# A change to a kernel

A Trainium2 kernel in raw Bass. Each change is traced through the code before it is run; then its result is given, and at the end why.

## The inputs

From the reference program:

~~~python
kernel_name = 'mk_gnn_preln_d1_gnn_r8_57709c'
_drawn_inputs = setup_inputs
def setup_inputs(seed: int=0):
    np.random.seed(seed)
    _w = jnp.asarray
    def _rec_inputs():
        import jax
        import jax.numpy as jnp
        _gk = jax.random.key(seed)
        x = -0.0003713 + 1 * jax.random.normal(jax.random.fold_in(_gk, 1), (12500, 128), jnp.float32)
        src = jax.random.randint(jax.random.fold_in(_gk, 2), (200000,), 0, 12500, jnp.int32)
        dst = jax.random.randint(jax.random.fold_in(_gk, 3), (200000,), 0, 12500, jnp.int32)
        _o = jnp.argsort(dst, stable=True)
        src = src[_o]
        dst = dst[_o]
        return (x, src, dst)
    x, src, dst = _rec_inputs()
    def _L0_gnn_setup():
        import jax, jax.numpy as jnp
        import numpy as np
        N, E, D, H = (12500, 75000, 128, 512)
        key = jax.random.key(seed)
        ks = jax.random.split(key, 9)
        s = 0.05
        return {'z': jax.random.normal(ks[0], (N, D), dtype=jnp.float32), 'edge_index': jax.random.randint(ks[1], (2, E), 0, N, dtype=jnp.int64), 'Wg': jax.random.normal(ks[2], (D, D), dtype=jnp.float32) * s, 'Ws': jax.random.normal(ks[3], (D, D), dtype=jnp.float32) * s, 'bg': jnp.zeros((D,), dtype=jnp.float32), 'W1': jax.random.normal(ks[4], (D, H), dtype=jnp.float32) * s, 'b1': jnp.zeros((H,), dtype=jnp.float32), 'W2': jax.random.normal(ks[5], (H, H), dtype=jnp.float32) * s, 'b2': jnp.zeros((H,), dtype=jnp.float32), 'W3': jax.random.normal(ks[6], (H, D), dtype=jnp.float32) * s, 'b3': jnp.zeros((D,), dtype=jnp.float32)}
    _L0_gnn_all = _L0_gnn_setup()
    _L0_gnn_in = {k: v for k, v in _L0_gnn_all.items() if k in ('Wg', 'Ws', 'bg', 'W1', 'b1', 'W2', 'b2', 'W3', 'b3')}
    del _L0_gnn_all
    return {'x': x, 'src': src, 'dst': dst, 'L0_gnn_Wg': _L0_gnn_in['Wg'], 'L0_gnn_Ws': _L0_gnn_in['Ws'], 'L0_gnn_bg': _L0_gnn_in['bg'], 'L0_gnn_W1': _L0_gnn_in['W1'], 'L0_gnn_b1': _L0_gnn_in['b1'], 'L0_gnn_W2': _L0_gnn_in['W2'], 'L0_gnn_b2': _L0_gnn_in['b2'], 'L0_gnn_W3': _L0_gnn_in['W3'], 'L0_gnn_b3': _L0_gnn_in['b3']}
def setup_inputs(seed=0):
    import zlib
    import numpy as np
    out = dict(_drawn_inputs(seed))
    spreads = {'L0_gnn_bg': (0.0, 0.1),
     'L0_gnn_b1': (0.0, 0.1),
     'L0_gnn_b2': (0.0, 0.1),
     'L0_gnn_b3': (0.0, 0.1)}
    factors = {}
    for name, (base, spread) in spreads.items():
        noise = np.random.default_rng([zlib.crc32(name.encode()), seed]).standard_normal(out[name].shape)
        drawn = base * np.exp(spread * noise) if base else spread * noise
        out[name] = jnp.asarray(drawn.astype(out[name].dtype))
    for name, factor in factors.items():
        out[name] = (out[name] * factor).astype(out[name].dtype)
    return out
~~~

## The kernel

This version passes the check below. Parts that the changes do not touch are left out, as marked.

~~~python
from contextlib import ExitStack
import numpy as np
import concourse.bass as bass
from concourse import mybir
ALU = mybir.AluOpType
ACT = mybir.ActivationFunctionType
AX = mybir.AxisListType
F32 = mybir.dt.float32
F16 = mybir.dt.float16
I32 = mybir.dt.int32
P = 128
ROWS = 16
GT = 8
GPI = 4
AHEAD = 2
RAWG = 6
BLK = 256
SPAN = 1024
SCALE = 1024.0
EPS = 1e-5
def at(eng, sem, value):
    if not isinstance(value, int) or value > 0:
        eng.wait_ge(sem, value)
def wait_alone(eng, sem, value, passed):
    eng.wait_ge(sem, value)
    eng.sem_inc(passed)
def gnn_program(nc, x, src, dst, Wg, Ws, bg, W1, b1, W2, b2, W3, b3, out):
    N, D = x.shape
    E = src.shape[0]
    H = W1.shape[1]
    HC = H // P
    NT = BLK // P
    TILES = -(-E // P)
    GROUPS = -(-TILES // GT)
    TURNS = -(-(GROUPS + AHEAD) // GPI)
    BLOCKS = -(-N // BLK)
    CHUNK = P * ROWS
    CHUNKS = N // CHUNK
    REST = N - CHUNKS * CHUNK
    RP, RR = REST // 2, 2
    TC = CHUNKS + 1
    IC = -(-TILES // P)
    FULLQ = (E // P) - (IC - 1) * P
    ODD = E % P
    TB = -(-IC // 4)
    RAWT = RAWG * GT
    assert D == P and TURNS == BLOCKS + 1 and REST and REST % 2 == 0 and ODD and TILES > RAWT + GPI * GT
    assert IC * P >= (GROUPS + 1) * GT
    assert RAWG == 2 * GPI - AHEAD and AHEAD % 2 == 0 and REST <= 2 * P and CHUNKS >= 3
    def tiles_in(g):
        return min(GT, TILES - g * GT) if isinstance(g, int) else GT
    def group(u, r):
        g = GPI * u + r - AHEAD
        return None if isinstance(g, int) and not 0 <= g < GROUPS else g
    with ExitStack() as ctx:
        def sb(name, shape, dt):
            return ctx.enter_context(nc.sbuf_tensor(name, shape, dt))
        def sem(name):
            return ctx.enter_context(nc.semaphore(name))
        table = nc.dram_tensor("h_table", (N, 2 * D), F16, kind="Internal").ap()
        wg = sb("wg", [P, D], F32)
        ws = sb("ws", [P, D], F32)
        w1 = sb("w1", [P, H], F32)
        w2 = sb("w2", [P, HC, H], F32)
        w3 = sb("w3", [P, HC, D], F32)
        bgc = sb("bgc", [P, 1], F32)
        b1c = sb("b1c", [P, HC], F32)
        b2c = sb("b2c", [P, HC], F32)
        b3r = sb("b3r", [1, D], F32)
# ... lines 70 to 92 left out
        verdict = sb("verdict", [1, 1], F32)
        general = sb("general", [1, 1], I32)
        xin = sb("xin", [P, CHUNKS * ROWS + RR, D], F32)
        raw = sb("raw", [P, RAWG, GT, D], F32)
        hval = sb("hval", [P, 2, ROWS, D], F32)
        pair = sb("pair", [P, 2, ROWS, 2 * D], F16)
        stats = sb("stats", [P, 2, ROWS, 6], F32)
        moments = sb("moments", [P, 2, ROWS, 2], F32)
        sdev = sb("sdev", [P, 2, ROWS], F32)
        scale = sb("scale", [P, 2, ROWS], F32)
        shift = sb("shift", [P, 2, ROWS], F32)
        onehot = sb("onehot", [P, 2, GT, P], F16)
        sums = sb("sums", [P, 2, SPAN], F32)
        tblk = sb("tblk", [P, NT, 2 * D], F16)
        xblk = sb("xblk", [P, NT, D], F32)
        h2T = dense[:, 0:HC * BLK].rearrange("p (c n) -> p c n", c=HC)
        h3T = dense[:, HC * BLK:2 * HC * BLK].rearrange("p (c n) -> p c n", c=HC)
        hownT, count, share, meanT, h1T = (dense[:, (2 * HC + k) * BLK:(2 * HC + k + 1) * BLK] for k in range(5))
        oblk = dense[:, (2 * HC + 5) * BLK:].rearrange("p (t d) -> p t d", t=NT)
        banks = ctx.enter_context(nc.psum_tensor("banks", [P, 8, 512], F32))
        seg_ps = [banks[:, b, 0:2 * P].rearrange("p (k w) -> p k w", k=2) for b in range(2)]
        own_ps = banks[:, 2, 0:BLK]
        out_ps = banks[:, 2, BLK:2 * BLK].rearrange("p (t d) -> p t d", t=NT)
        l1_ps = banks[:, 3, 0:BLK]
        l2_ps = [banks[:, 4 + c // 2, (c % 2) * BLK:(c % 2 + 1) * BLK] for c in range(HC)]
        l3_ps = [banks[:, 6 + c // 2, (c % 2) * BLK:(c % 2 + 1) * BLK] for c in range(HC)]
# ... lines 119 to 123 left out
        weights_in = sem("weights_in")
# ... lines 125 to 152 left out
        scale_done = sem("scale_done")
        shift_ready = sem("shift_ready")
        scaled = sem("scaled")
        high_ready = sem("high_ready")
        pair_ready = sem("pair_ready")
        table_in = [sem(f"table_in{s}") for s in range(2)]
        sums_clear = sem("sums_clear")
# ... lines 160 to 162 left out
        gathered = [sem(f"gathered{s}") for s in range(GPI)]
        onehot_ready = sem("onehot_ready")
        seg_done = sem("seg_done")
        added = sem("added")
        moved = sem("moved")
        xblk_in = sem("xblk_in")
        tblk_in = sem("tblk_in")
        own_turned = sem("own_turned")
        hownT_ready = sem("hownT_ready")
        count_ready = sem("count_ready")
        share_ready = sem("share_ready")
        mean_ready = sem("mean_ready")
        l1_done = sem("l1_done")
        h1_ready = sem("h1_ready")
# ... lines 177 to 181 left out
        oblk_ready = sem("oblk_ready")
        out_in = sem("out_in")
# ... lines 184 to 189 left out
        t_chunk = table[0:CHUNKS * CHUNK, :].rearrange("(c p r) d -> c p r d", p=P, r=ROWS)
        x_rest = x[CHUNKS * CHUNK:N, :].rearrange("(p r) d -> p r d", r=RR)
        t_rest = table[CHUNKS * CHUNK:N, :].rearrange("(p r) d -> p r d", r=RR)
        def chunk_rows(c):
            if c < CHUNKS:
                return P, ROWS, xin[:, c * ROWS:(c + 1) * ROWS]
            if c == CHUNKS:
                return RP, RR, xin[:, CHUNKS * ROWS:CHUNKS * ROWS + RR]
            return P, GT, raw[:, c - TC]
        def table_whole(eng):
            for s in range(2):
                eng.wait_ge(table_in[s], 16 * ((TC + 1 - s) // 2))
        def over_turns(eng, step):
            for u in range(3):
                step(u, u - 2 if u >= 2 else None)
            with eng.Fori(3, TURNS - 1) as u:
                step(u, u - 2)
            step(TURNS - 1, TURNS - 3)
        def over_blocks(eng, step):
            step(0, 0)
            with eng.Fori(1, BLOCKS - 1) as m:
                step(m, m)
            step(BLOCKS - 1, BLOCKS - 1)
        def again_over_blocks(eng, step):
            with eng.Fori(0, BLOCKS - 1) as m:
                step(m, m + BLOCKS)
            step(BLOCKS - 1, 2 * BLOCKS - 1)
        def over_all_tiles(eng, m, step):
            step(0, m * TILES + 1)
            with eng.Fori(1, TILES - 1) as t:
                step(t, m * TILES + t + 1)
            step(TILES - 1, (m + 1) * TILES)
        def is_general(eng):
            eng.wait_ge(general_ready, 1)
            return eng.value_load(general[0:1, 0:1], min_val=0, max_val=1) > 0
        def block_rows(m):
            if isinstance(m, int) and m == BLOCKS - 1:
                left = N - m * BLK
                return [(t, min(P, left - t * P)) for t in range(NT) if left > t * P]
            return None
        block = ctx.enter_context(nc.Block())
        @block.sync
        def _(sp):
            sp.dma_start(raw_idx[:], src[0:RAWT * P].rearrange("(g p j) -> p g j", p=P, j=GT)
                         ).then_inc(raw_idx_in, 16)
            for c in range(CHUNKS):
                sp.dma_start(xin[:, c * ROWS:(c + 1) * ROWS], x_chunk[c]).then_inc(x_in[c], 16)
            sp.dma_start(xin[0:RP, CHUNKS * ROWS:CHUNKS * ROWS + RR], x_rest).then_inc(x_in[CHUNKS], 16)
            for c in range(TC):
                s = c % 2
                p, rows, _held = chunk_rows(c)
                sp.wait_ge(pair_ready, c + 1)
                sp.dma_start(t_chunk[c] if c < CHUNKS else t_rest, pair[0:p, s, 0:rows]).then_inc(table_in[s], 16)
            def dense_io(m, k):
                parts = block_rows(m) or [(0, BLK)]
                inc = 16 * NT // len(parts)
                def rows(dram, t, n):
                    if n == BLK:
                        return dram[bass.ds(m * BLK, BLK), :].rearrange("(t p) d -> p t d", t=NT)
                    return dram[m * BLK + t * P:m * BLK + t * P + n, :]
                def held(buf, t, n):
                    return buf[:] if n == BLK else buf[0:n, t]
                at(sp, oblk_ready, k)
                for t, n in parts:
                    sp.dma_start(held(tblk, t, n), rows(table, t, n)).then_inc(tblk_in, inc)
                for t, n in parts:
                    sp.dma_start(held(xblk, t, n), rows(x, t, n)).then_inc(xblk_in, inc)
                sp.wait_ge(oblk_ready, k + 1)
                for t, n in parts:
                    sp.dma_start(rows(out, t, n), held(oblk, t, n)).then_inc(out_in, inc)
            table_whole(sp)
            over_blocks(sp, dense_io)
            again = is_general(sp)
            sp.wait_ge(out_in, 16 * NT * BLOCKS)
            with sp.If(again):
                again_over_blocks(sp, dense_io)
                sp.wait_ge(out_in, 2 * 16 * NT * BLOCKS)
        @block.gpsimd
        def _(pool):
            nc.gpsimd.memset(ident[:], 0.0).then_inc(ident_zero, 1)
            pool.wait_ge(ident_zero, 1)
            nc.gpsimd.affine_select(out=ident[:], in_=ident[:], compare_op=ALU.not_equal, fill=1.0, base=0,
                                    pattern=[[-1, P]], channel_multiplier=1).then_inc(ident_ready, 1)
            nc.gpsimd.iota(iota[:], pattern=[[1, BLK]], base=0, channel_multiplier=0,
                           allow_small_or_imprecise_dtypes=True).then_inc(iota_ready, 1)
            pool.wait_ge(ident_ready, 1)
            nc.gpsimd.tensor_copy(ident16[:], ident[:]).then_inc(ident_ready, 1)
            nc.gpsimd.iota(origin[:], pattern=[[BLK, TURNS], [0, GPI]], base=-BLK, channel_multiplier=0,
                           allow_small_or_imprecise_dtypes=True).then_inc(iota_ready, 1)
            pool.wait_ge(raw_idx_in, 16)
            for g in range(RAWG):
                for j in range(GT):
                    nc.gpsimd.indirect_dma_start(
                        out=raw[:, g, j, :], out_offset=None, in_=x,
                        in_offset=bass.IndirectOffsetOnAxis(ap=raw_idx[:, g, j:j + 1], axis=0),
                    ).then_inc(raw_in[g], 16)
            table_whole(pool)
            pool.wait_ge(turned, 2 * TB)
            def gather_step(u, m):
                for r in range(GPI):
                    g = group(u, r)
                    if g is None or isinstance(g, int) and g < RAWG:
                        continue
                    wait_alone(pool, idx_ready, g - RAWG + 1, issuing)
                    for j in range(tiles_in(g)):
                        nc.gpsimd.indirect_dma_start(
                            out=msgs[:, r, j, :], out_offset=None, in_=table,
                            in_offset=bass.IndirectOffsetOnAxis(ap=idx_slot[:, r, j:j + 1], axis=0),
                        ).then_inc(gathered[r], 16)
            over_turns(pool, gather_step)
            with pool.If(is_general(pool)):
                def gather_tile(t, n):
                    wait_alone(pool, gen_idx_ready, n, issuing)
                    nc.gpsimd.indirect_dma_start(
                        out=msgs[:, 0, 0, :], out_offset=None, in_=table,
                        in_offset=bass.IndirectOffsetOnAxis(ap=idx_slot[:, 0, 0:1], axis=0),
                    ).then_inc(gen_gathered, 16)
                with pool.Fori(0, BLOCKS) as m:
                    over_all_tiles(pool, m, gather_tile)
        @block.tensor
        def _(pe):
# ... lines 311 to 323 left out
            def segment(u, r):
                g = group(u, r)
                if g is None:
                    return
                b = r % 2
                n = tiles_in(g)
                if isinstance(g, int) and g < RAWG:
                    rows = pair[:, (TC + g) % 2]
                    arrived, count_in = pair_ready, TC + g + 1
                else:
                    rows = msgs[:, r]
                    arrived, count_in = gathered[r], 16 * GT * (u - 2) + 16 * n
                at(pe, added, g - 1)
                pe.wait_ge(onehot_ready, g + 1)
                pe.wait_ge(arrived, count_in)
                for j in range(n):
                    for half in range(2):
                        nc.tensor.matmul(seg_ps[b][:, 0], rows[:, j, half * D:(half + 1) * D],
                                         onehot[:, b, j, :], start=(j == 0 and half == 0),
                                         stop=(j == n - 1 and half == 1))
                for j in range(n):
                    mm = nc.tensor.matmul(seg_ps[b][:, 1], ones16[:], onehot[:, b, j, :],
                                          start=(j == 0), stop=(j == n - 1))
                mm.then_inc(seg_done, 1)
            def turn_own(k):
                pe.wait_ge(tblk_in, 16 * NT * (k + 1))
                at(pe, hownT_ready, k)
                for t in range(NT):
                    for half in range(2):
                        mm = nc.tensor.matmul(own_ps[:, t * P:(t + 1) * P], tblk[:, t, half * D:(half + 1) * D],
                                              ident16[:], start=(half == 0), stop=(half == 1))
                mm.then_inc(own_turned, 1)
            def layer1(k):
                pe.wait_ge(hownT_ready, k + 1)
                nc.tensor.matmul(l1_ps, ws[:], hownT[:], start=True, stop=False)
                pe.wait_ge(mean_ready, k + 1)
                nc.tensor.matmul(l1_ps, wg[:], meanT[:], start=False, stop=True).then_inc(l1_done, 1)
            def layer2(k):
                pe.wait_ge(h1_ready, k + 1)
                for c in range(HC):
                    mm = nc.tensor.matmul(l2_ps[c], w1[:, c * P:(c + 1) * P], h1T[:], start=True, stop=True)
                    if c % 2:
                        mm.then_inc(l2_done, 1)
            def layer3(k):
                pe.wait_ge(h2_ready, HC * (k + 1))
                for c in range(HC):
                    for q in range(HC):
                        mm = nc.tensor.matmul(l3_ps[c], w2[:, q, c * P:(c + 1) * P], h2T[:, q],
                                              start=(q == 0), stop=(q == HC - 1))
                    if c % 2:
                        mm.then_inc(l3_done, 1)
            def layer4(k):
                at(pe, oblk_ready, k)
                for t in range(NT):
                    nc.tensor.matmul(out_ps[:, t], ones32[:], b3r[:], start=True, stop=False)
                    if t == 0:
                        pe.wait_ge(h3_ready, HC * (k + 1))
                    for q in range(HC):
                        mm = nc.tensor.matmul(out_ps[:, t], h3T[:, q, t * P:(t + 1) * P], w3[:, q],
                                              start=False, stop=(q == HC - 1))
                mm.then_inc(l4_done, 1)
# ... lines 385 to 401 left out
                layer3(k)
                layer4(k)
            def step(u, m):
                segment(u, 0)
                if m is not None:
                    turn_own(m)
                segment(u, 1)
                if m is not None:
                    layer1(m)
                segment(u, 2)
                if m is not None:
                    layer2(m)
                segment(u, 3)
                if m is not None:
                    layer3(m)
                    layer4(m)
                if isinstance(u, int) and u == 1:
                    pe.wait_ge(weights_in, 16 * 9)
                    pe.wait_ge(worst_ready, 1)
                    nc.tensor.matmul(excess_ps, worst[:], ident[:], start=True, stop=True
                                     ).then_inc(excess_turned, 1)
                    pe.wait_ge(general_ready, 1)
            pe.wait_ge(dst_turned, TB)
            pe.wait_ge(ident_ready, 2)
            over_turns(pe, step)
            dense_block(BLOCKS - 1, BLOCKS - 1)
# ... lines 428 to 434 left out
        def _(act):
            act.dma_start(raw_dst[:], dst[0:RAWT * P].rearrange("(g p j) -> p g j", p=P, j=GT)
                          ).then_inc(raw_dst_in, 16)
            for k, (a, s) in enumerate(((src, src_in), (dst, dst_in))):
                act.dma_start(stage[:, k, 0:IC - 1, :],
                              a[0:(IC - 1) * P * P].rearrange("(c q e) -> q c e", q=P, e=P)).then_inc(s, 16)
                act.wait_ge(stage_padded, k + 1)
                act.dma_start(stage[0:FULLQ, k, IC - 1, :],
                              a[(IC - 1) * P * P:E - ODD].rearrange("(q e) -> q e", e=P)).then_inc(s, 16)
                act.dma_start(stage[FULLQ:FULLQ + 1, k, IC - 1, 0:ODD],
                              a[E - ODD:E].rearrange("(q e) -> q e", q=1)).then_inc(s, 16)
            def load_weights():
                for to, frm in ((wg[:], Wg), (ws[:], Ws), (w1[:], W1),
                                (w2[:], W2.rearrange("(k p) n -> p k n", p=P)),
                                (w3[:], W3.rearrange("(k p) n -> p k n", p=P)),
                                (bgc[:], bg.rearrange("(p o) -> p o", o=1)),
                                (b1c[:], b1.rearrange("(c p) -> p c", p=P)),
                                (b2c[:], b2.rearrange("(c p) -> p c", p=P)),
                                (b3r[:], b3.rearrange("(o d) -> o d", o=1))):
                    act.dma_start(to, frm, allow_slow_non_contiguous=frm is not W1).then_inc(weights_in, 16)
            def norm_sdev(c):
                s = c % 2
                p, rows, _held = chunk_rows(c)
                act.wait_ge(moments_done, c + 1)
                nc.scalar.activation(sdev[0:p, s, 0:rows], moments[0:p, s, 0:rows, 1], ACT.Sqrt,
                                     bias=eps[0:p, 0:1], scale=1 / SCALE ** 2).then_inc(sdev_ready, 1)
            def norm_scale(c):
                s = c % 2
                p, rows, held = chunk_rows(c)
                at(act, pair_ready, c - 1)
                act.wait_ge(shift_ready, c + 1)
                for r in range(rows):
                    ins = nc.scalar.activation(hval[0:p, s, r], held[0:p, r], ACT.Relu,
                                               bias=shift[0:p, s, r:r + 1], scale=scale[0:p, s, r:r + 1])
                ins.then_inc(scaled, 1)
                act.wait_ge(scaled, c + 1)
                if c - 2 >= TC:
                    act.wait_ge(seg_done, c - 2 - TC + 1)
                elif c >= 2:
                    act.wait_ge(table_in[s], 16 * (c // 2))
                nc.scalar.copy(pair[0:p, s, 0:rows, 0:D], hval[0:p, s, 0:rows]).then_inc(high_ready, 1)
            def cast_stage():
                for k, s in enumerate((src_in, dst_in)):
                    act.wait_ge(s, 48)
                    nc.scalar.copy(stagef[:, k], stage[:, k]).then_inc(stage_cast, 1)
            def take_dst():
                for q in range(TB):
                    n = min(4, IC - 4 * q)
                    act.wait_ge(turned, TB + q + 1)
                    nc.scalar.copy(dst_all[:, 4 * q * P:(4 * q + n) * P], turn_ps[TB + q][:, 0:n * P]
                                   ).then_inc(dst_turned, 1)
# ... lines 486 to 488 left out
            def take_base():
                act.wait_ge(base_spread, 1)
                nc.scalar.copy(base_all[:], base_ps).then_inc(base_ready, 1)
            act.wait_ge(consts_ready, 1)
            norm_sdev(0)
            for c in range(TC + RAWG):
                if c + 1 < TC + RAWG:
                    norm_sdev(c + 1)
                norm_scale(c)
                if c == 0:
                    load_weights()
                if c == 1:
                    cast_stage()
                if c == TC - 3:
                    take_dst()
                if c == TC - 2:
                    take_base()
            act.wait_ge(weights_in, 16 * 9)
            def dense_block(m, k):
                act.wait_ge(own_turned, k + 1)
                nc.scalar.mul(hownT[:], own_ps, 1 / SCALE).then_inc(hownT_ready, 1)
                act.wait_ge(l1_done, k + 1)
# ... lines 511 to 525 left out
        def _(dve):
            nc.vector.memset(stage[:, 0, IC - 1, :], 0).then_inc(stage_padded, 1)
            nc.vector.memset(stage[:, 1, IC - 1, :], N).then_inc(stage_padded, 1)
            nc.vector.memset(eps[:], EPS / SCALE ** 2)
            nc.vector.memset(ones32[:], 1.0)
            nc.vector.memset(ones16[:], 1.0).then_inc(consts_ready, 1)
            def norm_stats(c):
                s = c % 2
                p, rows, held = chunk_rows(c)
                if c < TC:
                    dve.wait_ge(x_in[c], 16)
                else:
                    dve.wait_ge(raw_in[c - TC], 16 * GT)
                for r in range(rows):
                    ins = nc.vector.bn_stats(stats[0:p, s, r], held[0:p, r])
                ins.then_inc(stats_done, 1)
                dve.wait_ge(stats_done, c + 1)
                for r in range(rows):
                    ins = nc.vector.bn_aggr(moments[0:p, s, r], stats[0:p, s, r])
                ins.then_inc(moments_done, 1)
            def norm_shift(c):
                s = c % 2
                p, rows, _held = chunk_rows(c)
                dve.wait_ge(sdev_ready, c + 1)
                nc.vector.reciprocal(scale[0:p, s, 0:rows], sdev[0:p, s, 0:rows]).then_inc(scale_done, 1)
                dve.wait_ge(scale_done, c + 1)
                nc.vector.scalar_tensor_tensor(out=shift[0:p, s, 0:rows], in0=moments[0:p, s, 0:rows, 0],
                                               scalar=-1.0, in1=scale[0:p, s, 0:rows],
                                               op0=ALU.mult, op1=ALU.mult).then_inc(shift_ready, 1)
            def norm_low(c):
                s = c % 2
                p, rows, _held = chunk_rows(c)
                dve.wait_ge(high_ready, c + 1)
                nc.vector.tensor_tensor(pair[0:p, s, 0:rows, D:2 * D], hval[0:p, s, 0:rows],
                                        pair[0:p, s, 0:rows, 0:D], ALU.subtract).then_inc(pair_ready, 1)
            def take_idx():
                for q in range(TB):
                    lo = 4 * q * P
                    hi = min(lo + 4 * P, IC * P)
                    dve.wait_ge(turned, q + 1)
                    nc.vector.tensor_copy(idx_all[:, lo:hi], turn_ps[q][:, 0:hi - lo]).then_inc(idx_turned, 1)
                dve.wait_ge(idx_turned, TB)
                dve.wait_ge(raw_idx_in, 16)
                nc.vector.tensor_copy(idx_all[:, 0:RAWT], raw_idx[:].rearrange("p g j -> p (g j)"))
                for g in range(RAWG, RAWG + GPI):
                    nc.vector.tensor_copy(idx_slot[:, (g + AHEAD) % GPI], idx_all[:, g * GT:(g + 1) * GT]
                                          ).then_inc(idx_ready, 1)
            def take_rel():
                dve.wait_ge(base_ready, 1)
                dve.wait_ge(iota_ready, 2)
                nc.vector.tensor_tensor(rel_all[:].rearrange("p (g j) -> p g j", j=GT),
                                        dst_all[:, 0:GROUPS * GT].rearrange("p (g j) -> p g j", j=GT),
                                        base_all[:].unsqueeze(2).to_broadcast([P, GROUPS, GT]),
                                        ALU.subtract).then_inc(rel_ready, 1)
                nc.vector.tensor_tensor(offset[:], base_all[:], origin[:, AHEAD:AHEAD + GROUPS],
                                        ALU.subtract).then_inc(rel_ready, 1)
                dve.wait_ge(rel_ready, 2)
                nc.vector.tensor_scalar(offset_row[:], offset[0:1, :], 0.0, float(SPAN - P), ALU.max, ALU.min
                                        ).then_inc(offset_ready, 1)
                dve.wait_ge(offset_ready, 1)
# ... lines 586 to 599 left out
            def settle():
                dve.wait_ge(excess_turned, 1)
                nc.vector.tensor_reduce(verdict[:], excess_ps, AX.X, ALU.max).then_inc(verdict_ready, 1)
                dve.wait_ge(verdict_ready, 1)
                nc.vector.tensor_scalar(general[:], verdict[:], 0.0, None, ALU.is_gt).then_inc(general_ready, 1)
            def make_onehot(g, b):
                nc.vector.tensor_tensor(onehot[:, b], iota[:, 0:P].unsqueeze(1).to_broadcast([P, GT, P]),
                                        rel_all[:, bass.ds(g * GT, GT)].unsqueeze(2).to_broadcast([P, GT, P]),
                                        ALU.is_equal).then_inc(onehot_ready, 1)
            def add_sums(g, b):
                first = dve.value_load(offset_row[0:1, bass.ds(g, 1)], min_val=0, max_val=SPAN - P)
                at(dve, added, g)
                dve.wait_ge(seg_done, g + 1)
                window = sums[:, :, bass.ds(first, P)]
                nc.vector.tensor_tensor(window, seg_ps[b], window, ALU.add).then_inc(added, 1)
            def fill_idx(g, r):
                nc.vector.tensor_copy(idx_slot[:, r], idx_all[:, bass.ds(g * GT, GT)]).then_inc(idx_ready, 1)
            def move_on(u):
                if not isinstance(u, int) or u > 1:
                    dve.wait_ge(mean_ready, u - 1)
                parts = SPAN // BLK
                for c in range(parts - 1):
                    nc.vector.tensor_copy(sums[:, :, c * BLK:(c + 1) * BLK], sums[:, :, (c + 1) * BLK:(c + 2) * BLK]
                                          ).then_inc(moved, 1)
                    dve.wait_ge(moved, parts * (u - 1) + c + 1)
                nc.vector.memset(sums[:, :, (parts - 1) * BLK:], 0.0).then_inc(moved, 1)
                wait_alone(dve, moved, parts * u, dve_passed)
            def mean(k, total, number):
                nc.vector.tensor_scalar(count[:], number, 1.0, SCALE, ALU.max, ALU.mult).then_inc(count_ready, 1)
                dve.wait_ge(count_ready, k + 1)
                nc.vector.reciprocal(share[:], count[:]).then_inc(share_ready, 1)
                dve.wait_ge(share_ready, k + 1)
                nc.vector.tensor_tensor(meanT[:], total, share[:], ALU.mult).then_inc(mean_ready, 1)
            def residual(k):
                dve.wait_ge(xblk_in, 16 * NT * (k + 1))
                dve.wait_ge(l4_done, k + 1)
                at(dve, out_in, 16 * NT * k)
                nc.vector.tensor_tensor(oblk[:], out_ps, xblk[:], ALU.add).then_inc(oblk_ready, 1)
            def step(u, m):
                for r in range(GPI):
                    g = group(u, r)
                    if g is None:
                        continue
                    static = isinstance(g, int)
                    if not static or g > 0:
                        add_sums(g - 1, (r - 1) % 2)
                    if static and g == 0:
                        make_onehot(0, 0)
                    if not static or g + 1 < GROUPS:
                        make_onehot(g + 1, (r + 1) % 2)
                    if not static or RAWG < g and g + GPI - 1 < GROUPS:
                        fill_idx(g + GPI - 1, (r + GPI - 1) % GPI)
                    if static and g + 1 < RAWG:
                        if g + 3 < RAWG:
                            norm_stats(TC + g + 3)
                        if g + 2 < RAWG:
                            norm_shift(TC + g + 2)
                        norm_low(TC + g + 1)
                    if r == 0:
                        dve.wait_ge(added, g)
                        if m is not None:
                            mean(m, sums[:, 0, 0:BLK], sums[:, 1, 0:BLK])
                        move_on(u)
                if isinstance(u, int) and u == 1:
                    settle()
                if m is not None:
                    residual(m)
            norm_stats(0)
            for c in range(TC):
                norm_stats(c + 1)
# ... lines 670 to 674 left out
            norm_stats(TC + 1)
            norm_shift(TC)
            norm_low(TC - 1)
            nc.vector.memset(sums[:], 0.0).then_inc(sums_clear, 1)
            take_rel()
            norm_stats(TC + 2)
            norm_shift(TC + 1)
            norm_low(TC)
            dve.wait_ge(sums_clear, 1)
            judge()
            over_turns(dve, step)
            add_sums(GROUPS - 1, (GROUPS - 1) % 2)
            dve.wait_ge(added, GROUPS)
            mean(BLOCKS - 1, sums[:, 0, 0:BLK], sums[:, 1, 0:BLK])
            residual(BLOCKS - 1)
            with dve.If(is_general(dve)):
                def spread_tile(t, n):
                    nc.vector.tensor_copy(idx_slot[:, 0, 0:1], idx_all[:, bass.ds(t, 1)]).then_inc(gen_idx_ready, 1)
                    nc.vector.tensor_scalar(onehot[:, 0, 0:NT, :].rearrange("p t w -> p (t w)"), iota[:],
                                            dst_all[:, bass.ds(t, 1)], None, ALU.is_equal
                                            ).then_inc(gen_onehot, 1)
                    wait_alone(dve, gen_seg, n, dve_passed)
# ... lines 697 to 705 left out
_INS = ['x', 'src', 'dst', 'L0_gnn_Wg', 'L0_gnn_Ws', 'L0_gnn_bg', 'L0_gnn_W1', 'L0_gnn_b1',
        'L0_gnn_W2', 'L0_gnn_b2', 'L0_gnn_W3', 'L0_gnn_b3']
def kernel(**inputs):
# ... lines 709 to 712 left out
    for name in _INS:
        a = np.ascontiguousarray(inputs[name])
        arrays[f"in_{name}_dram"] = a
        args.append(nc.dram_tensor(f"in_{name}_dram", a.shape, mybir.dt.from_np(a.dtype), kind="ExternalInput").ap())
    args.append(nc.dram_tensor("out_0_dram", tuple(inputs['x'].shape), F32, kind="ExternalOutput").ap())
# ... lines 718 to 721 left out
~~~

## The check

Each version is built for the chip and then run in the instruction-level simulator with its race detector on. The run must end, and the outputs must be finite and agree with the reference within bounds. A version can fail by a data race, a semaphore race, a deadlock, NaN or inf, wrong values, a read of memory that it has not written, or a refusal by the build. The simulator fills memory that was never written with NaN and refuses most reads of bytes that still belong to an earlier tile.

## Change 1, to the kernel above

~~~diff
--- before.py
+++ after.py
@@ -10,10 +10,12 @@
 I32 = mybir.dt.int32
 P = 128
 ROWS = 16
+DVE_ROWS = 3
 GT = 8
 GPI = 4
 AHEAD = 2
-RAWG = 6
+RAWG = 10
+OWN = 4
 BLK = 256
 SPAN = 1024
 SCALE = 1024.0
@@ -46,7 +48,7 @@
     RAWT = RAWG * GT
     assert D == P and TURNS == BLOCKS + 1 and REST and REST % 2 == 0 and ODD and TILES > RAWT + GPI * GT
     assert IC * P >= (GROUPS + 1) * GT
-    assert RAWG == 2 * GPI - AHEAD and AHEAD % 2 == 0 and REST <= 2 * P and CHUNKS >= 3
+    assert RAWG == 3 * GPI - AHEAD and AHEAD % 2 == 0 and REST <= 2 * P and CHUNKS >= 3
     def tiles_in(g):
         return min(GT, TILES - g * GT) if isinstance(g, int) else GT
     def group(u, r):
@@ -93,7 +95,7 @@
         verdict = sb("verdict", [1, 1], F32)
         general = sb("general", [1, 1], I32)
         xin = sb("xin", [P, CHUNKS * ROWS + RR, D], F32)
-        raw = sb("raw", [P, RAWG, GT, D], F32)
+        raw = sb("raw", [P, OWN, GT, D], F32)
         hval = sb("hval", [P, 2, ROWS, D], F32)
         pair = sb("pair", [P, 2, ROWS, 2 * D], F16)
         stats = sb("stats", [P, 2, ROWS, 6], F32)
@@ -105,14 +107,16 @@
         sums = sb("sums", [P, 2, SPAN], F32)
         tblk = sb("tblk", [P, NT, 2 * D], F16)
         xblk = sb("xblk", [P, NT, D], F32)
+        tlast = pair[:, 0, 0:NT]
+        xlast = hval[:, 0, 0:NT]
         h2T = dense[:, 0:HC * BLK].rearrange("p (c n) -> p c n", c=HC)
         h3T = dense[:, HC * BLK:2 * HC * BLK].rearrange("p (c n) -> p c n", c=HC)
         hownT, count, share, meanT, h1T = (dense[:, (2 * HC + k) * BLK:(2 * HC + k + 1) * BLK] for k in range(5))
         oblk = dense[:, (2 * HC + 5) * BLK:].rearrange("p (t d) -> p t d", t=NT)
         banks = ctx.enter_context(nc.psum_tensor("banks", [P, 8, 512], F32))
         seg_ps = [banks[:, b, 0:2 * P].rearrange("p (k w) -> p k w", k=2) for b in range(2)]
-        own_ps = banks[:, 2, 0:BLK]
-        out_ps = banks[:, 2, BLK:2 * BLK].rearrange("p (t d) -> p t d", t=NT)
+        own_ps = banks[:, 3, BLK:2 * BLK]
+        out_ps = banks[:, 2, 0:BLK].rearrange("p (t d) -> p t d", t=NT)
         l1_ps = banks[:, 3, 0:BLK]
         l2_ps = [banks[:, 4 + c // 2, (c % 2) * BLK:(c % 2 + 1) * BLK] for c in range(HC)]
         l3_ps = [banks[:, 6 + c // 2, (c % 2) * BLK:(c % 2 + 1) * BLK] for c in range(HC)]
@@ -167,6 +171,8 @@
         moved = sem("moved")
         xblk_in = sem("xblk_in")
         tblk_in = sem("tblk_in")
+        xlast_in = sem("xlast_in")
+        tlast_in = sem("tlast_in")
         own_turned = sem("own_turned")
         hownT_ready = sem("hownT_ready")
         count_ready = sem("count_ready")
@@ -190,12 +196,16 @@
         t_chunk = table[0:CHUNKS * CHUNK, :].rearrange("(c p r) d -> c p r d", p=P, r=ROWS)
         x_rest = x[CHUNKS * CHUNK:N, :].rearrange("(p r) d -> p r d", r=RR)
         t_rest = table[CHUNKS * CHUNK:N, :].rearrange("(p r) d -> p r d", r=RR)
+        def raw_rows(g):
+            return raw[:, g] if g < OWN else xin[:, (g - OWN) * GT:(g - OWN + 1) * GT]
         def chunk_rows(c):
             if c < CHUNKS:
                 return P, ROWS, xin[:, c * ROWS:(c + 1) * ROWS]
             if c == CHUNKS:
                 return RP, RR, xin[:, CHUNKS * ROWS:CHUNKS * ROWS + RR]
-            return P, GT, raw[:, c - TC]
+            return P, GT, raw_rows(c - TC)
+        def dve_rows(c):
+            return max(1, DVE_ROWS * chunk_rows(c)[1] // ROWS)
         def table_whole(eng):
             for s in range(2):
                 eng.wait_ge(table_in[s], 16 * ((TC + 1 - s) // 2))
@@ -227,6 +237,8 @@
                 left = N - m * BLK
                 return [(t, min(P, left - t * P)) for t in range(NT) if left > t * P]
             return None
+        def is_last(k):
+            return isinstance(k, int) and k == BLOCKS - 1
         block = ctx.enter_context(nc.Block())
         @block.sync
         def _(sp):
@@ -235,33 +247,55 @@
             for c in range(CHUNKS):
                 sp.dma_start(xin[:, c * ROWS:(c + 1) * ROWS], x_chunk[c]).then_inc(x_in[c], 16)
             sp.dma_start(xin[0:RP, CHUNKS * ROWS:CHUNKS * ROWS + RR], x_rest).then_inc(x_in[CHUNKS], 16)
+            for to, frm in ((wg[:], Wg), (ws[:], Ws), (w1[:], W1),
+                            (w2[:], W2.rearrange("(k p) n -> p k n", p=P)),
+                            (w3[:], W3.rearrange("(k p) n -> p k n", p=P)),
+                            (bgc[:], bg.rearrange("(p o) -> p o", o=1)),
+                            (b1c[:], b1.rearrange("(c p) -> p c", p=P)),
+                            (b2c[:], b2.rearrange("(c p) -> p c", p=P)),
+                            (b3r[:], b3.rearrange("(o d) -> o d", o=1))):
+                sp.dma_start(to, frm, allow_slow_non_contiguous=frm is not W1).then_inc(weights_in, 16)
             for c in range(TC):
                 s = c % 2
                 p, rows, _held = chunk_rows(c)
                 sp.wait_ge(pair_ready, c + 1)
                 sp.dma_start(t_chunk[c] if c < CHUNKS else t_rest, pair[0:p, s, 0:rows]).then_inc(table_in[s], 16)
+            def parts_of(m):
+                parts = block_rows(m) or [(0, BLK)]
+                return [(t, n, 16 * NT // len(parts)) for t, n in parts]
+            def rows(dram, m, t, n):
+                if n == BLK:
+                    return dram[bass.ds(m * BLK, BLK), :].rearrange("(t p) d -> p t d", t=NT)
+                return dram[m * BLK + t * P:m * BLK + t * P + n, :]
+            def held(buf, t, n):
+                return buf[:] if n == BLK else buf[0:n, t]
+            def load_block(m, tbuf, tsem, xbuf, xsem):
+                for t, n, inc in parts_of(m):
+                    sp.dma_start(held(tbuf, t, n), rows(table, m, t, n)).then_inc(tsem, inc)
+                for t, n, inc in parts_of(m):
+                    sp.dma_start(held(xbuf, t, n), rows(x, m, t, n)).then_inc(xsem, inc)
+            def store_block(m, k):
+                sp.wait_ge(oblk_ready, k + 1)
+                for t, n, inc in parts_of(m):
+                    sp.dma_start(rows(out, m, t, n), held(oblk, t, n)).then_inc(out_in, inc)
             def dense_io(m, k):
-                parts = block_rows(m) or [(0, BLK)]
-                inc = 16 * NT // len(parts)
-                def rows(dram, t, n):
-                    if n == BLK:
-                        return dram[bass.ds(m * BLK, BLK), :].rearrange("(t p) d -> p t d", t=NT)
-                    return dram[m * BLK + t * P:m * BLK + t * P + n, :]
-                def held(buf, t, n):
-                    return buf[:] if n == BLK else buf[0:n, t]
                 at(sp, oblk_ready, k)
-                for t, n in parts:
-                    sp.dma_start(held(tblk, t, n), rows(table, t, n)).then_inc(tblk_in, inc)
-                for t, n in parts:
-                    sp.dma_start(held(xblk, t, n), rows(x, t, n)).then_inc(xblk_in, inc)
-                sp.wait_ge(oblk_ready, k + 1)
-                for t, n in parts:
-                    sp.dma_start(rows(out, t, n), held(oblk, t, n)).then_inc(out_in, inc)
+                load_block(m, tblk, tblk_in, xblk, xblk_in)
+                store_block(m, k)
             table_whole(sp)
-            over_blocks(sp, dense_io)
+            dense_io(0, 0)
+            with sp.Fori(1, BLOCKS - 2) as m:
+                dense_io(m, m)
+            sp.wait_ge(oblk_ready, BLOCKS - 2)
+            load_block(BLOCKS - 2, tblk, tblk_in, xblk, xblk_in)
+            load_block(BLOCKS - 1, tlast, tlast_in, xlast, xlast_in)
+            store_block(BLOCKS - 2, BLOCKS - 2)
+            store_block(BLOCKS - 1, BLOCKS - 1)
             again = is_general(sp)
             sp.wait_ge(out_in, 16 * NT * BLOCKS)
             with sp.If(again):
+                sp.sem_inc(tblk_in, 16 * NT)
+                sp.sem_inc(xblk_in, 16 * NT)
                 again_over_blocks(sp, dense_io)
                 sp.wait_ge(out_in, 2 * 16 * NT * BLOCKS)
         @block.gpsimd
@@ -278,9 +312,11 @@
                            allow_small_or_imprecise_dtypes=True).then_inc(iota_ready, 1)
             pool.wait_ge(raw_idx_in, 16)
             for g in range(RAWG):
+                if g >= OWN:
+                    pool.wait_ge(scaled, 2 * ((g - OWN) * GT // ROWS + 1))
                 for j in range(GT):
                     nc.gpsimd.indirect_dma_start(
-                        out=raw[:, g, j, :], out_offset=None, in_=x,
+                        out=raw_rows(g)[:, j, :], out_offset=None, in_=x,
                         in_offset=bass.IndirectOffsetOnAxis(ap=raw_idx[:, g, j:j + 1], axis=0),
                     ).then_inc(raw_in[g], 16)
             table_whole(pool)
@@ -332,7 +368,7 @@
                     arrived, count_in = pair_ready, TC + g + 1
                 else:
                     rows = msgs[:, r]
-                    arrived, count_in = gathered[r], 16 * GT * (u - 2) + 16 * n
+                    arrived, count_in = gathered[r], 16 * GT * (u - 3) + 16 * n
                 at(pe, added, g - 1)
                 pe.wait_ge(onehot_ready, g + 1)
                 pe.wait_ge(arrived, count_in)
@@ -346,11 +382,15 @@
                                           start=(j == 0), stop=(j == n - 1))
                 mm.then_inc(seg_done, 1)
             def turn_own(k):
-                pe.wait_ge(tblk_in, 16 * NT * (k + 1))
-                at(pe, hownT_ready, k)
+                if is_last(k):
+                    pe.wait_ge(tlast_in, 16 * NT)
+                else:
+                    pe.wait_ge(tblk_in, 16 * NT * (k + 1))
+                at(pe, h1_ready, k)
+                tbuf = tlast if is_last(k) else tblk[:]
                 for t in range(NT):
                     for half in range(2):
-                        mm = nc.tensor.matmul(own_ps[:, t * P:(t + 1) * P], tblk[:, t, half * D:(half + 1) * D],
+                        mm = nc.tensor.matmul(own_ps[:, t * P:(t + 1) * P], tbuf[:, t, half * D:(half + 1) * D],
                                               ident16[:], start=(half == 0), stop=(half == 1))
                 mm.then_inc(own_turned, 1)
             def layer1(k):
@@ -402,18 +442,22 @@
                 layer3(k)
                 layer4(k)
             def step(u, m):
-                segment(u, 0)
-                if m is not None:
+                early = m is not None and not (isinstance(u, int) and u == 2)
+                if early:
                     turn_own(m)
-                segment(u, 1)
-                if m is not None:
                     layer1(m)
-                segment(u, 2)
-                if m is not None:
                     layer2(m)
-                segment(u, 3)
-                if m is not None:
                     layer3(m)
+                    if not is_last(m + 1):
+                        layer4(m)
+                for r in range(GPI):
+                    segment(u, r)
+                if m is not None and (not early or is_last(m + 1)):
+                    if not early:
+                        turn_own(m)
+                        layer1(m)
+                        layer2(m)
+                        layer3(m)
                     layer4(m)
                 if isinstance(u, int) and u == 1:
                     pe.wait_ge(weights_in, 16 * 9)
@@ -443,15 +487,6 @@
                               a[(IC - 1) * P * P:E - ODD].rearrange("(q e) -> q e", e=P)).then_inc(s, 16)
                 act.dma_start(stage[FULLQ:FULLQ + 1, k, IC - 1, 0:ODD],
                               a[E - ODD:E].rearrange("(q e) -> q e", q=1)).then_inc(s, 16)
-            def load_weights():
-                for to, frm in ((wg[:], Wg), (ws[:], Ws), (w1[:], W1),
-                                (w2[:], W2.rearrange("(k p) n -> p k n", p=P)),
-                                (w3[:], W3.rearrange("(k p) n -> p k n", p=P)),
-                                (bgc[:], bg.rearrange("(p o) -> p o", o=1)),
-                                (b1c[:], b1.rearrange("(c p) -> p c", p=P)),
-                                (b2c[:], b2.rearrange("(c p) -> p c", p=P)),
-                                (b3r[:], b3.rearrange("(o d) -> o d", o=1))):
-                    act.dma_start(to, frm, allow_slow_non_contiguous=frm is not W1).then_inc(weights_in, 16)
             def norm_sdev(c):
                 s = c % 2
                 p, rows, _held = chunk_rows(c)
@@ -463,16 +498,17 @@
                 p, rows, held = chunk_rows(c)
                 at(act, pair_ready, c - 1)
                 act.wait_ge(shift_ready, c + 1)
-                for r in range(rows):
+                for r in range(dve_rows(c), rows):
                     ins = nc.scalar.activation(hval[0:p, s, r], held[0:p, r], ACT.Relu,
                                                bias=shift[0:p, s, r:r + 1], scale=scale[0:p, s, r:r + 1])
                 ins.then_inc(scaled, 1)
-                act.wait_ge(scaled, c + 1)
+                act.wait_ge(scaled, 2 * (c + 1))
                 if c - 2 >= TC:
                     act.wait_ge(seg_done, c - 2 - TC + 1)
                 elif c >= 2:
                     act.wait_ge(table_in[s], 16 * (c // 2))
-                nc.scalar.copy(pair[0:p, s, 0:rows, 0:D], hval[0:p, s, 0:rows]).then_inc(high_ready, 1)
+                nc.scalar.activation(pair[0:p, s, 0:rows, 0:D], hval[0:p, s, 0:rows], ACT.Relu
+                                     ).then_inc(high_ready, 1)
             def cast_stage():
                 for k, s in enumerate((src_in, dst_in)):
                     act.wait_ge(s, 48)
@@ -495,8 +531,6 @@
                 if c + 1 < TC + RAWG:
                     norm_sdev(c + 1)
                 norm_scale(c)
-                if c == 0:
-                    load_weights()
                 if c == 1:
                     cast_stage()
                 if c == TC - 3:
@@ -529,6 +563,7 @@
             nc.vector.memset(eps[:], EPS / SCALE ** 2)
             nc.vector.memset(ones32[:], 1.0)
             nc.vector.memset(ones16[:], 1.0).then_inc(consts_ready, 1)
+            nc.vector.memset(sums[:], 0.0).then_inc(sums_clear, 1)
             def norm_stats(c):
                 s = c % 2
                 p, rows, held = chunk_rows(c)
@@ -545,19 +580,25 @@
                 ins.then_inc(moments_done, 1)
             def norm_shift(c):
                 s = c % 2
-                p, rows, _held = chunk_rows(c)
+                p, rows, held = chunk_rows(c)
                 dve.wait_ge(sdev_ready, c + 1)
                 nc.vector.reciprocal(scale[0:p, s, 0:rows], sdev[0:p, s, 0:rows]).then_inc(scale_done, 1)
                 dve.wait_ge(scale_done, c + 1)
                 nc.vector.scalar_tensor_tensor(out=shift[0:p, s, 0:rows], in0=moments[0:p, s, 0:rows, 0],
                                                scalar=-1.0, in1=scale[0:p, s, 0:rows],
                                                op0=ALU.mult, op1=ALU.mult).then_inc(shift_ready, 1)
+                dve.wait_ge(shift_ready, c + 1)
+                for r in range(dve_rows(c)):
+                    ins = nc.vector.tensor_scalar(hval[0:p, s, r], held[0:p, r], scale[0:p, s, r:r + 1],
+                                                  shift[0:p, s, r:r + 1], ALU.mult, ALU.add)
+                ins.then_inc(scaled, 1)
             def norm_low(c):
                 s = c % 2
                 p, rows, _held = chunk_rows(c)
                 dve.wait_ge(high_ready, c + 1)
-                nc.vector.tensor_tensor(pair[0:p, s, 0:rows, D:2 * D], hval[0:p, s, 0:rows],
-                                        pair[0:p, s, 0:rows, 0:D], ALU.subtract).then_inc(pair_ready, 1)
+                nc.vector.scalar_tensor_tensor(out=pair[0:p, s, 0:rows, D:2 * D], in0=hval[0:p, s, 0:rows],
+                                               scalar=0.0, in1=pair[0:p, s, 0:rows, 0:D],
+                                               op0=ALU.max, op1=ALU.subtract).then_inc(pair_ready, 1)
             def take_idx():
                 for q in range(TB):
                     lo = 4 * q * P
@@ -631,10 +672,14 @@
                 dve.wait_ge(share_ready, k + 1)
                 nc.vector.tensor_tensor(meanT[:], total, share[:], ALU.mult).then_inc(mean_ready, 1)
             def residual(k):
-                dve.wait_ge(xblk_in, 16 * NT * (k + 1))
+                if is_last(k):
+                    dve.wait_ge(xlast_in, 16 * NT)
+                else:
+                    dve.wait_ge(xblk_in, 16 * NT * (k + 1))
                 dve.wait_ge(l4_done, k + 1)
                 at(dve, out_in, 16 * NT * k)
-                nc.vector.tensor_tensor(oblk[:], out_ps, xblk[:], ALU.add).then_inc(oblk_ready, 1)
+                nc.vector.tensor_tensor(oblk[:], out_ps, xlast if is_last(k) else xblk[:], ALU.add
+                                        ).then_inc(oblk_ready, 1)
             def step(u, m):
                 for r in range(GPI):
                     g = group(u, r)
@@ -643,6 +688,10 @@
                     static = isinstance(g, int)
                     if not static or g > 0:
                         add_sums(g - 1, (r - 1) % 2)
+                    if r == 0:
+                        dve.wait_ge(added, g)
+                        if m is not None:
+                            mean(m, sums[:, 0, 0:BLK], sums[:, 1, 0:BLK])
                     if static and g == 0:
                         make_onehot(0, 0)
                     if not static or g + 1 < GROUPS:
@@ -656,14 +705,11 @@
                             norm_shift(TC + g + 2)
                         norm_low(TC + g + 1)
                     if r == 0:
-                        dve.wait_ge(added, g)
-                        if m is not None:
-                            mean(m, sums[:, 0, 0:BLK], sums[:, 1, 0:BLK])
                         move_on(u)
+                    if r == 2 and m is not None:
+                        residual(m)
                 if isinstance(u, int) and u == 1:
                     settle()
-                if m is not None:
-                    residual(m)
             norm_stats(0)
             for c in range(TC):
                 norm_stats(c + 1)
@@ -675,7 +721,6 @@
             norm_stats(TC + 1)
             norm_shift(TC)
             norm_low(TC - 1)
-            nc.vector.memset(sums[:], 0.0).then_inc(sums_clear, 1)
             take_rel()
             norm_stats(TC + 2)
             norm_shift(TC + 1)
@@ -685,7 +730,9 @@
             over_turns(dve, step)
             add_sums(GROUPS - 1, (GROUPS - 1) % 2)
             dve.wait_ge(added, GROUPS)
+            dve.wait_ge(l1_done, BLOCKS - 1)
             mean(BLOCKS - 1, sums[:, 0, 0:BLK], sums[:, 1, 0:BLK])
+            residual(BLOCKS - 2)
             residual(BLOCKS - 1)
             with dve.If(is_general(dve)):
                 def spread_tile(t, n):
~~~

### Trace

1. The hunks, in order.
- Constants: DVE_ROWS=3, RAWG 6→10, OWN=4; the assert becomes RAWG == 3*GPI-AHEAD.
- `raw` shrinks to OWN groups.
- `tlast` and `xlast` alias `pair[:,0,0:2]` and `hval[:,0,0:2]`.
- `own_ps` moves to the upper half of bank 3, `out_ps` to the lower half of bank 2.
- New semaphores xlast_in and tlast_in.
- `raw_rows` places groups 4..9 in xin; `dve_rows`; `is_last`.
- SP issues the weight loads; the last two blocks are loaded together.
- Pool waits on `scaled` before reusing xin.
- PE: gathered base is u-3, turn_own waits on h1_ready, the dense layers are reordered.
- ACT: part of the rows, `scaled` at 2*(c+1), Relu in the high copy.
- DVE: sums memset early, norm_shift writes hval rows and increments `scaled`, norm_low takes max, mean and residual move.

2. Sizes: TILES=1563, GROUPS=196, TURNS=50, BLOCKS=49, CHUNKS=6, REST=212, TC=7. The assert gives 10 = 12-2, and RAWT=80 with 1563 > 112. `raw` shrinks from 6 to 4 groups, so space is no concern.

3. xin reuse: groups 4,5 take rows 0..15 (chunk 0), 6,7 chunk 1, 8,9 chunk 2. Pool waits for `scaled` at 2, 4, 6. Is the chunk dead by then? That depends on who increments `scaled`.

4. `scaled` now has two producers. ACT: `ins.then_inc(scaled, 1)` after rows 3..15. DVE: the same increment at the end of norm_shift, rows 0..2. ACT then does `act.wait_ge(scaled, 2 * (c + 1))`. Does reaching 2 mean DVE(0) plus ACT(0)?
- ACT issues norm_sdev(0), norm_sdev(1), then norm_scale(0). So sdev_ready can be 2 before any row of norm_scale(0) has finished.
- DVE's printed tail order is norm_stats(c+1), norm_shift(c), norm_low(c-1); five lines of the first loop are left out. The tail shows it for certain: norm_shift(TC) precedes norm_low(TC-1), and norm_shift(TC+1) precedes norm_low(TC).
- norm_shift(TC) waits for sdev_ready TC+1, supplied by norm_sdev(TC), issued ahead of norm_scale(TC-1). It never waits on ACT's rows of chunk TC-1; the first DVE wait implying those is `high_ready` in norm_low(TC-1), which comes later.
So with c=6, a value of 14 can be 7 DVE + 7 ACT, or 8 DVE + 6 ACT. In the second case ACT passes while its own activations of chunk 6 are unfinished, then copies hval. Different increments can meet one wait. In the passing code only ACT incremented `scaled`, so the value was exact.

5. Does anything else close step 4? `at(act, pair_ready, c - 1)` holds ACT back, not DVE. shift_ready is incremented before DVE's hval rows. Neither orders DVE(c+1) behind ACT(c). Pool's waits on 2, 4, 6 carry the same ambiguity if the left-out loop follows the tail's order; a gather could then overwrite xin rows still being read. The pattern recurs in the static turns: at g, norm_shift(TC+g+2) precedes norm_low(TC+g+1).

6. hval WAR: norm_shift(c) overwrites the slot of c-2. In the tail order norm_low(c-2) came first and waited for high_ready c-1, so ACT's copy is finished. DVE's own read is earlier, and norm_shift(c)'s wait for `scale_done`, which a later DVE instruction raises, covers it. That closes.

7. Index slots. take_idx fills groups RAWG..RAWG+3 = 10..13 and brings idx_ready to 4. In turn 3, u is a loop value, so `not static` holds at g=10 and `fill_idx(g + GPI - 1, ...)` fills group 13 in slot 3 a second time. Was this so before? Then the initial fills were 6..9; static g=6 was skipped by `RAWG < g`, g=7..9 filled 10..12, and dynamic g=10 filled 13: one fill each. Now the static guard covers none of them.
- The repeat writes idx_slot[:,3] while Pool's gather of 13, released by idx_ready 4, may be reading it: nothing orders them.
- idx_ready becomes 5 at g=10. Gather 14 waits for 14-10+1 = 5, so it may read slot 0 before fill 14 (the sixth increment) and write msgs[:,0] while PE still reads group 10. This is a second fault, a data race with wrong rows behind it, met much later than step 4.

8. Gather counts on PE: first use at u=3 gives 16*8*0+128 = 128, correct for gathered[r].

9. PE/DVE cycle at turn 2: PE runs segments 6..9 before dense block 0. DVE at r=2 (g=8) does make_onehot(9) and norm_low(TC+9), then residual(0). Segment 9 needs added 8, onehot_ready 10 and pair_ready TC+10, all supplied before that residual. No deadlock. ACT's norm_scale(TC+9) waits for seg_done 8, group 7, which is reachable.

10. Last turn: u=49 has g=194, 195, then None, so the r==2 residual is skipped. Block 47's residual is taken after the loop with `residual(BLOCKS - 2)`, then block 48's. SP loads both blocks up front, so the order holds.

11. Banks: own_ps and l1_ps share bank 3. turn_own waits for h1_ready k, after ACT read l1; layer1 waits for hownT_ready, after ACT read own_ps. Both accesses are ordered. dense_block is partly left out.

12. tlast and xlast: SP waits for oblk_ready 47, far after the raw groups used pair and hval. Rows 84..127 of part 1 hold old finite data.

13. Negative rows from DVE's affine step: Relu in the high copy and `ALU.max` in norm_low clamp both halves, so the values agree.

14. Ranking: the two-producer `scaled` wait comes in the normalisation phase, before any turn; the repeated fill comes at turn 3. Both lack an ordering edge on every schedule. The forecast is a semaphore race on `scaled`, with a data race around idx_slot and msgs as the next candidate.

Verdict before the run: it fails with a semaphore race (chance of passing: 4 in 100).

### Result

The version failed with a semaphore race.

~~~text
SemaphoreRace: DVE (I-2044) increments semaphore 146:scaled from 2 to 3 and is not ordered after Activation (I-1531)'s wait for it >= 2, which can be met by Activation (I-1529) (incremented it to 2) and also by this update: on hardware the wait may pass after either.
~~~

## Trying a fix

Step 4's fault: DVE I-2044 raises `scaled` from 2 to 3, unordered with Activation I-1531's wait for 2, which I-1529 completes. Each producer needs its own count, in Pool's waits too. Step 7's repeated fill of group 13 is mended by filling three slots first.

~~~diff
--- before.py
+++ after.py
@@ -158,4 +158,5 @@
         shift_ready = sem("shift_ready")
         scaled = sem("scaled")
+        dve_scaled = sem("dve_scaled")
         high_ready = sem("high_ready")
         pair_ready = sem("pair_ready")
@@ -314,5 +315,6 @@
             for g in range(RAWG):
                 if g >= OWN:
-                    pool.wait_ge(scaled, 2 * ((g - OWN) * GT // ROWS + 1))
+                    pool.wait_ge(scaled, (g - OWN) * GT // ROWS + 1)
+                    pool.wait_ge(dve_scaled, (g - OWN) * GT // ROWS + 1)
                 for j in range(GT):
                     nc.gpsimd.indirect_dma_start(
@@ -503,5 +505,6 @@
                                                bias=shift[0:p, s, r:r + 1], scale=scale[0:p, s, r:r + 1])
                 ins.then_inc(scaled, 1)
-                act.wait_ge(scaled, 2 * (c + 1))
+                act.wait_ge(scaled, c + 1)
+                act.wait_ge(dve_scaled, c + 1)
                 if c - 2 >= TC:
                     act.wait_ge(seg_done, c - 2 - TC + 1)
@@ -592,5 +595,5 @@
                     ins = nc.vector.tensor_scalar(hval[0:p, s, r], held[0:p, r], scale[0:p, s, r:r + 1],
                                                   shift[0:p, s, r:r + 1], ALU.mult, ALU.add)
-                ins.then_inc(scaled, 1)
+                ins.then_inc(dve_scaled, 1)
             def norm_low(c):
                 s = c % 2
@@ -609,5 +612,5 @@
                 dve.wait_ge(raw_idx_in, 16)
                 nc.vector.tensor_copy(idx_all[:, 0:RAWT], raw_idx[:].rearrange("p g j -> p (g j)"))
-                for g in range(RAWG, RAWG + GPI):
+                for g in range(RAWG, RAWG + GPI - 1):
                     nc.vector.tensor_copy(idx_slot[:, (g + AHEAD) % GPI], idx_all[:, g * GT:(g + 1) * GT]
                                           ).then_inc(idx_ready, 1)
~~~

Each count now has one in-order producer, so ACT's copy and Pool's reuse of `xin` wait for both engines' exact chunk. Groups 10, 11 and 12 are filled first and turn 3 fills 13 as the fourth; group 14's fill is the fifth, after `add_sums(10)`. The new costs are one semaphore and a few waits. The main risk is a dense-phase fault, or an alias in left-out lines, hidden until now. Chance of passing: 82 in 100.

The patched version passed the check.

The patched version passes, so the `scaled` race is gone and no other fault showed; it was not run on a chip. Separate counts cure the fault and add only order that the shared rows need, at the price of one semaphore. The whole split of rows between DVE and ACT is kept. The hunk in `take_idx` follows from the code, but no run tested it alone. No other printed place needs mending for `scaled`.

## Why change 1 failed

The deciding rule is in the message: a wait for at least a count does not prove that one producer has made its counted increment when another producer's later, unordered increment can also meet it. An increment that the wait did not count is safe if it is ordered after the wait or after the increments counted. Before the change ACT alone incremented `scaled`, so the value was exact.

A chip could be harmed (not run): ACT could copy `hval` rows its own activations have not finished, and the Trainium skill's Vector page says an unguarded same-engine read-after-write can be stale, a ScalarE case included. Pool's gather could also overwrite `xin` rows still being read.

The trace in hindsight. Step 4 decided it, and step 5 rightly extended it to Pool's waits. The message shows the pattern of step 4 already at c=0. That settles the doubt about the left-out lines of the first DVE loop, at least for its start: had norm_low(0) come before norm_shift(1), its wait on `high_ready` would have ordered the increment after ACT's wait.

Step 7's second fault holds in the code, but no run reported it, since the run of change 1 ended on `scaled`. The patched version lacks it: `range(RAWG, RAWG + GPI - 1)` fills 10 to 12, group 13 is filled once, at g=10, and gather 14's wait for 5 is met by group 14's own fill. Step 11 rests partly on left-out `dense_block` lines, and the pass of the patched version agrees with it.

To carry over. When a change splits one stage's work between two engines, check whether both increment one semaphore and whether the faster one can supply its next increment before the slower one's current; a wait on the sum then does not prove that the slower engine's current share has finished.
